# A change to a kernel

A Trainium2 kernel in Tile. Each change is traced through the code before it is run; then its result is given, and at the end why.

## The inputs

From the reference program:

~~~python
kernel_name = 'mk_perceiver_d1_seqx_r4_5a2f39'
~~~

The reference program's inputs, by name, type and shape:

~~~text
x: float32 [2, 256, 512]
ctx_2048: float32 [2, 4096, 512]
itok_BxS_0_1023: int32 [2, 256]
L0_xattn_W_kvc: float32 [512, 128]
L0_xattn_W_dq: float32 [512, 192]
L0_xattn_W_uq: float32 [192, 2048]
L0_xattn_W_qr: float32 [192, 1024]
L0_xattn_W_uk: float32 [128, 2048]
L0_xattn_W_kr: float32 [128, 64]
L0_xattn_W_uv: float32 [128, 2048]
L0_xattn_W_o: float32 [2048, 512]
L0_attn_Wq: float32 [512, 1024]
L0_attn_Wk: float32 [512, 512]
L0_attn_Wv: float32 [512, 512]
L0_attn_Wo: float32 [1024, 512]
L0_ffn_w_gate: float32 [1408, 512]
L0_ffn_w_up: float32 [1408, 512]
L0_ffn_w_down: float32 [512, 1408]
L0_ffn_up_reorder_index: int32 [512]
L0_ffn_down_reorder_index: int32 [1408]
~~~

## The kernel

This version passes the check below. Parts that the changes do not touch are left out, as marked.

~~~python
from contextlib import ExitStack
import numpy as np
import concourse.bass as bass
import concourse.tile as tile
from concourse import bass_utils, mybir
from concourse._compat import with_exitstack
F32 = mybir.dt.float32
F16 = mybir.dt.float16
BF = mybir.dt.bfloat16
I32 = mybir.dt.int32
AF = mybir.ActivationFunctionType
ALU = mybir.AluOpType
AX = mybir.AxisListType
PSUM = bass.MemoryType.PSUM
DRAM = bass.MemoryType.DRAM
B, S, D = 2, 256, 512
LK = 4096
H1, HD1, KVC, QC, RD = 16, 128, 128, 192, 64
HD = 64
FI = 1408
NW = 9
NT = B * S // 128
NM = FI // 128
WS = 64.0
IWS = 1.0 / 64.0
NEG = -1e30
SC1 = float(1.0 / np.sqrt(np.float32(HD1 + RD)))
NBUF = dict(L=2, Q=1, QA=1, M=4, R=4, OC=2, NA=2, G=3, ST=4, V=5, FA=2, FB=4, U=4)
PBUF = dict(acc=2, sc=2, tr=2, mm=2)
@with_exitstack
def tile_perceiver_block(
    ctx: ExitStack,
    tc: tile.TileContext,
    x: bass.AP,
    ctxT: bass.AP,
    ipk: bass.AP,
    seg8_in: bass.AP,
    segr_in: bass.AP,
    wdq: bass.AP,
    wuqT: bass.AP,
    wukT: bass.AP,
    wuvT: bass.AP,
    wo1: bass.AP,
    wqr: bass.AP,
    wkvp: bass.AP,
    wqkv: bass.AP,
    wo2: bass.AP,
    wgu: bass.AP,
    wd: bass.AP,
    cs_k: bass.AP,
    cpk: bass.AP,
    out: bass.AP,
):
    nc = tc.nc
    act, dve, pool, pe, sp = nc.scalar, nc.vector, nc.gpsimd, nc.tensor, nc.sync
    cst = ctx.enter_context(tc.tile_pool(name="cst", bufs=1))
    wk = ctx.enter_context(tc.tile_pool(name="wk", bufs=1))
    sm = ctx.enter_context(tc.tile_pool(name="sm", bufs=3))
    dr = ctx.enter_context(tc.tile_pool(name="dr", bufs=1, space=DRAM))
    ps = ctx.enter_context(tc.tile_pool(name="ps", bufs=2, space=PSUM))
    tab = dr.tile([B * LK, 224], F32, name="tab")
    tabs = dr.tile([B * 256, 224], F32, name="tabs")
    gd = dr.tile([NT * 128, NW, 224], F32, name="gd")
    def T(cls, shape, dt, name):
        return wk.tile(shape, dt, name=name, tag=cls, bufs=NBUF[cls])
    def P(cls, shape, dt, name):
        return ps.tile(shape, dt, name=name, tag=cls, bufs=PBUF[cls])
    def C(shape, dt, name):
        return cst.tile(shape, dt, name=name)
    def Z(shape, dt, name):
        return sm.tile(shape, dt, name=name)
    def split(hi, lo, src, scale=1.0):
        act.activation(hi, src, AF.Copy, scale=scale)
        if scale == 1.0:
            dve.tensor_sub(lo, src, hi)
        else:
            dve.scalar_tensor_tensor(lo, src, scale, hi, ALU.mult, ALU.subtract)
    def mm3(acc, ahi, alo, bhi, blo, first, last):
        pe.matmul(acc, ahi, bhi, start=first, stop=False)
        pe.matmul(acc, ahi, blo, start=False, stop=False)
        pe.matmul(acc, alo, bhi, start=False, stop=last)
    def merge(main, *fills):
        fills = [[f, n, 0.0] for f, n in fills]
        for _ in main:
            for f in fills:
                f[2] += f[1]
                while f[2] >= 1.0:
                    f[2] -= 1.0
                    next(f[0], None)
    def drain(*gens):
        for g in gens:
            for _ in g:
                pass
    seg8 = T("V", [128, 16], I32, "seg8")
    sp.dma_start(seg8, seg8_in)
    ipk_s = C([128, NT + 4 + NM], I32, "ipk_s")
    segr = T("V", [1, B * S], I32, "segr")
    sp.dma_start(segr, segr_in)
    sp.dma_start(ipk_s, ipk)
    wkvp_s = T("OC", [128, 1088], F32, "wkvp_s")
    sp.dma_start(wkvp_s, wkvp)
    cp = C([128, 840], F32, "cp")
    act.dma_start(cp, cpk)
    segq, ui, di = ipk_s[:, 0:NT], ipk_s[:, NT:NT + 4], ipk_s[:, NT + 4:NT + 4 + NM]
    ident, tri, iota = cp[:, 0:128], cp[:, 128:256], cp[:, 256:384]
    csq = cp[:, 384:640].rearrange("p (t s d) -> p t s d", t=2, s=2)
    hotf, offm = cp[:, 640:768], cp[:, 768:840]
    xs = [C([128, D], F32, f"xs{t}") for t in range(NT)]
    id16 = C([128, 128], F16, "id16")
    dve.tensor_copy(id16, ident)
    mhalf = C([128, 1], F32, "mhalf")
    pool.memset(mhalf, -0.5)
    hot = C([128, 128], BF, "hot")
    dve.tensor_copy(hot, hotf)
    segmx = C([1, 1], F32, "segmx")
    dve.tensor_reduce(segmx, segr, AX.X, ALU.max)
    nblk = C([1, 1], I32, "nblk")
    dve.tensor_scalar(nblk, segmx, 1.0 / 256.0, 0.5 + 1.0 / 512.0, ALU.mult, ALU.add)
    gi = C([128, NT], I32, "gi")
    dve.tensor_scalar(gi, segq, -8.0, 0.0, ALU.add, ALU.max)
    gis = C([128, NT], I32, "gis")
    dve.tensor_scalar(gis[:, 0:2], gi[:, 0:2], 247.0, None, ALU.min)
    dve.tensor_scalar(gis[:, 2:4], gi[:, 2:4], 247.0, 256.0, ALU.min, ALU.add)
    dve.tensor_scalar(gi[:, 2:4], gi[:, 2:4], float(LK), None, ALU.add)
    dl = T("U", [128, 16], F32, "dl")
    dve.tensor_scalar(dl, seg8, 8.0, None, ALU.min)
# ... lines 127 to 140 left out
    act.copy(wkv[:, :, 128:192], pw[:, 0:256].rearrange("p (k r) -> p k r", r=64))
    def rope(dst, src, tt, nh, a=None, b=None):
        s3 = src.rearrange("p (h d) -> p h d", d=64)
        if a is None:
# ... lines 145 to 147 left out
        b3 = b[:, 0:nh * 64].rearrange("p (h d) -> p h d", d=64)
        cos = tt[:, 0:1, :].broadcast_to([128, nh, 64])
        sin = tt[:, 1:2, :].broadcast_to([128, nh, 64])
        dve.tensor_mul(a3, s3, cos)
        dve.tensor_mul(b3[:, :, 0:32], s3[:, :, 32:64], sin[:, :, 0:32])
        dve.tensor_mul(b3[:, :, 32:64], s3[:, :, 0:32], sin[:, :, 32:64])
        pool.tensor_add(dst, a[:, 0:nh * 64], b[:, 0:nh * 64])
    def table_block(dst, b, cols, rows, room=None):
        if room is None:
            ct = T("M", [128, 4, 256], F32, "ct")
            cs = T("U", [128, 2, 2, RD], F32, "cs")
            tbs = [T("FA", [128, 224], F32, "tb") for _ in range(2)]
            ra, kf = T("V", [128, 2, 2, 64], F32, "ra"), T("FB", [128, 2, 64], F32, "kf")
        else:
            big = T(room, [128, 2112], F32, "tblk")
            ct = big[:, 0:1024].rearrange("p (k s) -> p k s", k=4)
            cs = big[:, 1024:1280].rearrange("p (a b d) -> p a b d", a=2, b=2)
            tbs = [big[:, 1280 + i * 224:1504 + i * 224] for i in range(2)]
            ra = big[:, 1728:1984].rearrange("p (a b d) -> p a b d", a=2, b=2)
            kf = big[:, 1984:2112].rearrange("p (a d) -> p a d", a=2)
        sp.dma_start(ct, ctxT[b].rearrange("(k p) s -> p k s", p=128)[:, :, cols])
        act.dma_start(cs, cs_k[cols, :, :].rearrange("(t p) s d -> p t s d", p=128))
        for kt in range(2):
            pt = P("mm", [128, 512], F32, "pt")
            for k in range(4):
                pe.matmul(pt[:, 0:192], ct[:, k, kt * 128:(kt + 1) * 128], wkv[:, k, :],
                          start=(k == 0), stop=(k == 3))
            tb = tbs[kt]
            act.copy(tb[:, 0:128], pt[:, 0:128])
            rope(kf[:, kt], pt[:, 128:192], cs[:, kt], 1, ra[:, kt, 0], ra[:, kt, 1])
            th = tb.bitcast(F16)
            dve.tensor_copy(th[:, 256:384].rearrange("p (a d) -> p a d", a=2), kf[:, kt, None, :].broadcast_to([128, 2, RD]))
            dve.tensor_sub(th[:, 384:448], kf[:, kt], th[:, 256:320])
            sp.dma_start(dst[rows(kt), :], tb)
    for b in range(B):
        table_block(tabs, b, slice(0, 256), lambda kt: slice(b * 256 + kt * 128, b * 256 + (kt + 1) * 128))
    for t in range(NT):
        sp.dma_start(xs[t], x[t * 128:(t + 1) * 128, :])
    def norm(src, dst):
        st = Z([128, 6], F32, "bn")
        dve.bn_stats(st, src)
        mv = Z([128, 2], F32, "mv")
        dve.bn_aggr(mv, st)
        ve = Z([128, 1], F32, "ve")
        dve.tensor_scalar(ve, mv[:, 1:2], 1e-5, None, ALU.add)
        rs = Z([128, 1], F32, "rs")
        pool.tensor_tensor(rs, ve, mhalf, ALU.pow)
        dve.tensor_scalar(dst, src, mv[:, 0:1], rs, ALU.subtract, ALU.mult)
    def transpose_split(src, hi, lo):
        pt = P("tr", [128, 512], F32, "ptr")
        for k in range(4):
            pe.transpose(pt[:, k * 128:(k + 1) * 128], src[:, k * 128:(k + 1) * 128], ident)
        split(hi, lo, pt.rearrange("p (k t) -> p k t", k=4))
    wql = T("Q", [128, 6, 1024], F16, "wql")
    wdqh, wdql, wqrh, wqrl = wql[:, 0], wql[:, 1], wql[:, 2:4], wql[:, 4:6]
    st = T("ST", [128, 1024], F32, "wst")
    sp.dma_start(st.rearrange("p (k c) -> p k c", k=4), wdq.rearrange("(k p) c -> p k c", p=128))
    split(wdqh, wdql, st, WS)
    qc = T("G", [128, 3, 512], F16, "qc")
    qc1h, qc1l, qc2 = qc[:, 0], qc[:, 1], qc[:, 2]
    def q_latent(b):
        pq = P("mm", [128, 512], F32, "pq")
        xhl = [T("V", [128, 2, 4, 128], F16, f"xhl{t}") for t in range(2)]
# ... lines 211 to 214 left out
        for t in range(2):
            for c in range(2):
                for k in range(4):
                    w = slice(k * 256 + c * 128, k * 256 + c * 128 + 128)
                    o = slice(c * 256 + t * 128, c * 256 + t * 128 + 128)
                    mm3(pq[:, o], wdqh[:, w], wdql[:, w], xhl[t][:, 0, k, :], xhl[t][:, 1, k, :], k == 0, k == 3)
        cc = slice(b * 256, (b + 1) * 256)
        split(qc1h[:, cc], qc1l[:, cc], pq[:, 0:256], IWS)
        act.activation(qc2[:, cc], pq[:, 256:512], AF.Copy, scale=IWS)
        dve.scalar_tensor_tensor(qc2[64:128, cc], pq[64:128, 256:512], IWS, qc2[64:128, cc], ALU.mult, ALU.subtract)
    Ahl = T("QA", [128, 2, 2, 16, 128], F16, "Ahl")
    Ah, Al = Ahl[:, 0], Ahl[:, 1]
    def a_heads(h4):
        wq_s = T("ST", [128, 4, 256], F32, "wq_s")
        sp.dma_start(wq_s, wuqT[:, h4 * 4:h4 * 4 + 4, :])
        wk_s = T("FA", [128, 4, 128], F32, "wk_s")
        sp.dma_start(wk_s, wukT[:, h4 * 4:h4 * 4 + 4, :])
        for c in range(2):
            pa = P("acc", [128, 512], F32, "pa")
            for h in range(4):
                pe.matmul(pa[:, h * 128:(h + 1) * 128], wq_s[:, h, c * 128:(c + 1) * 128], wk_s[:, h, :],
                          start=True, stop=True)
            split(Ah[:, c, h4 * 4:h4 * 4 + 4, :].rearrange("p h c -> p (h c)"),
                  Al[:, c, h4 * 4:h4 * 4 + 4, :].rearrange("p h c -> p (h c)"), pa, WS)
    for b in range(B):
        q_latent(b)
    for h4 in range(4):
        a_heads(h4)
    for k in range(2):
        st = T("ST", [128, 1024], F32, "wst")
        sp.dma_start(st, wqr[k * 128:(k + 1) * 128, :])
        split(wqrh[:, k, :], wqrl[:, k, :], st, WS)
    nb = nc.values_load(nblk[0:1, 0:1], min_val=0, max_val=LK // 256)
    def gather(src, idx):
        Gs = [T("L", [128, 2, NW * 224], F32, "Gt") for _ in range(2)]
        for t in range(NT):
            pool.indirect_dma_start(out=Gs[t // 2][:, t % 2], out_offset=None, in_=src,
                                    in_offset=bass.IndirectOffsetOnAxis(ap=idx[:, t:t + 1], axis=0))
        for t in range(NT):
            pool.dma_start(gd[t * 128:(t + 1) * 128].rearrange("p w c -> p (w c)"), Gs[t // 2][:, t % 2])
    with tc.If(nb > 1) as far:
        for b in range(B):
            table_block(tab, b, slice(0, 256), lambda kt: slice(b * LK + kt * 128, b * LK + (kt + 1) * 128), "L")
        with tc.For_i(1, nb, 1) as j:
            for b in range(B):
                table_block(tab, b, bass.ds(j * 256, 256),
                            lambda kt: bass.ds(j * 256 + b * LK + kt * 128, 128), "L")
        gather(tab, gi)
    with far.Else():
        gather(tabs, gis)
    def q_rope(tt, qs):
        c = slice(tt * 128, tt * 128 + 128)
        for n in range(2):
            w = slice(n * 512, (n + 1) * 512)
            pr = P("acc", [128, 512], F32, "pr")
            pe.matmul(pr, qc1h[:, c], wqrh[:, 0, w], start=True, stop=False)
            pe.matmul(pr, qc1l[:, c], wqrh[:, 0, w], start=False, stop=False)
            pe.matmul(pr, qc1h[:, c], wqrl[:, 0, w], start=False, stop=False)
            pe.matmul(pr, qc2[:, c], wqrh[:, 1, w], start=False, stop=False)
            pe.matmul(pr, qc2[:, c], wqrl[:, 1, w], start=False, stop=True)
            qf = T("V", [128, 512], F32, "qf")
            rope(qf, pr, csq[:, tt % 2], 8)
# ... lines 277 to 280 left out
    def q_rope_t(qs, qrS):
        for h8 in range(2):
            pt = P("tr", [128, 8, 128], F16, "ptq")
            for h in range(8):
                pe.transpose(pt[:, h, :], qs[:, h8 * 8 + h].rearrange("p a d -> p (a d)"), id16)
            act.copy(qrS[:, :, h8 * 8:h8 * 8 + 8].rearrange("p t h -> p h t"), pt)
            yield
    def q_nope(tt, qkh, qkl):
        cc = slice(tt * 128, (tt + 1) * 128)
        for h4 in range(4):
            pk = P("mm", [128, 4, 128], F32, "pk")
            for h in range(4):
                hh = h4 * 4 + h
                o = pk[:, h, :]
                pe.matmul(o, Ah[:, 0, hh, :], qc1h[:, cc], start=True, stop=False)
                pe.matmul(o, Ah[:, 0, hh, :], qc1l[:, cc], start=False, stop=False)
                pe.matmul(o, Al[:, 0, hh, :], qc1h[:, cc], start=False, stop=False)
                pe.matmul(o, Ah[:, 1, hh, :], qc2[:, cc], start=False, stop=False)
                pe.matmul(o, Al[:, 1, hh, :], qc2[:, cc], start=False, stop=True)
            split(qkh[:, :, h4 * 4:h4 * 4 + 4].rearrange("p t h -> p h t"),
                  qkl[:, :, h4 * 4:h4 * 4 + 4].rearrange("p t h -> p h t"), pk, IWS)
            yield
    Bh = T("L", [128, 16, 512], F16, "Bh")
    Bl = T("L", [128, 16, 512], F16, "Bl")
    def b_heads():
        for h2 in range(8):
            wv_s = T("FB", [128, 2, 128], F32, "wv_s")
            sp.dma_start(wv_s, wuvT[:, h2 * 2:h2 * 2 + 2, :])
            wo_s = T("NA", [128, 2, 512], F32, "wo_s")
            sp.dma_start(wo_s, wo1[:, h2 * 2:h2 * 2 + 2, :])
            for h in range(2):
                pb = P("sc", [128, 512], F32, "pb")
                pe.matmul(pb, wv_s[:, h, :], wo_s[:, h, :], start=True, stop=True)
                split(Bh[:, h2 * 2 + h, :], Bl[:, h2 * 2 + h, :], pb, WS)
            yield
    qrS = [None] * NT
    qkhl = [None] * NT
    def queries():
        qs = [None] * NT
        for tt in range(NT + 1):
            if tt < NT:
                qs[tt] = T("ST", [128, 16, 2, 64], F16, "qs")
                qkhl[tt] = T("M", [128, 2, 128, 16], F16, f"qkhl{tt}")
                yield from q_rope(tt, qs[tt])
                yield from q_nope(tt, qkhl[tt][:, 0], qkhl[tt][:, 1])
            if tt >= 1:
                qrS[tt - 1] = T("R", [128, 128, 16], F16, f"qrS{tt - 1}")
                yield from q_rope_t(qs[tt - 1], qrS[tt - 1])
    kts, nats, ocs = {}, {}, {}
    def x_keys(tt):
        gt = gd[tt * 128:(tt + 1) * 128]
        kn = T("ST", [128, 2, 128, NW], F16, "kn")
        kr = T("ST", [128, 2, 128, NW], F16, "kr")
        kt = [kn[:, 0], kn[:, 1], kr[:, 0], kr[:, 1]]
        kts[tt] = kt
        Gs = []
        for w3 in range(3):
            Gs.append(T("G", [128, 3, 224], F32, "Gp"))
            sp.dma_start(Gs[w3], gt[:, w3 * 3:w3 * 3 + 3, :])
        yield
        for w3 in range(3):
            o = slice(w3 * 3, w3 * 3 + 3)
            G = Gs[w3]
            GH = G.bitcast(F16)
            pt = P("tr", [128, 3, 128], F32, "ptk")
            for w in range(3):
                pe.transpose(pt[:, w, :], G[:, w, 0:128], ident)
            split(kt[0][:, :, o].rearrange("p q w -> p w q"), kt[1][:, :, o].rearrange("p q w -> p w q"), pt)
            pr = P("tr", [128, 2, 3, 128], F16, "ptr2")
            for a in range(2):
                for w in range(3):
                    pe.transpose(pr[:, a, w, :], GH[:, w, 256 + a * 64:384 + a * 64], id16)
            act.copy(kr[:, :, :, o].rearrange("p a q w -> p a w q"), pr)
            yield
    def x_nat(tt, half):
        nat = T("NA", [72, 8, 128], F32, "nat")
        g0 = tt * 128 + half * 64
        for q in range(8):
            sp.dma_start(nat[q * NW:(q + 1) * NW, :, :],
                         gd[g0 + q:g0 + 64:8, :, 0:128].rearrange("g w c -> w g c"))
        nats[tt, half] = nat
    def x_scores(tt, g4):
        kth, ktl, krh, krl = kts[tt]
        qh, ql, qr = qkhl[tt][:, 0], qkhl[tt][:, 1], qrS[tt]
        pc = P("sc", [128, 4, 72], F32, "pc")
        pm = slice(tt * 32, tt * 32 + 8)
        for i in range(4):
            g = g4 * 4 + i
            q = slice(g * 8, g * 8 + 8)
            f = lambda a: a[:, q, :].rearrange("p a b -> p (a b)")
            o = pc[:, i, :]
            pe.matmul(o, f(qh), f(kth), start=True, stop=False)
            pe.matmul(o, f(qh), f(ktl), start=False, stop=False)
            pe.matmul(o, f(ql), f(kth), start=False, stop=False)
            pe.matmul(o, f(qr), f(krh), start=False, stop=False)
            pe.matmul(o, f(qr)[64:128], f(krl)[64:128], start=False, stop=False)
            pe.matmul(o, hot[pm, :], mk[pm, g].rearrange("p q w -> p (q w)"), start=False, stop=True)
        mx = Z([128, 4], F32, "mx")
        su = Z([128, 4], F32, "su")
        rc = Z([128, 4], F32, "rc")
        p = T("U", [128, 4, 72], F32, "p")
        dve.tensor_reduce(mx, pc, AX.X, ALU.max)
        dve.tensor_scalar(mx, mx, -SC1, None, ALU.mult)
        for i in range(4):
            act.activation(p[:, i, :], pc[:, i, :], AF.Exp, scale=SC1, bias=mx[:, i:i + 1], accum_out=su[:, i:i + 1])
        dve.reciprocal(rc, su)
        pool.tensor_mul(p, p, rc[:, :, None].broadcast_to([128, 4, 72]))
        return p
    def x_values(tt, g4, p):
        nat = nats[tt, g4 // 2]
        och, ocl = ocs[tt][:, 0], ocs[tt][:, 1]
        pt = P("tr", [72, 4, 128], F32, "ptp")
        for i in range(4):
            pe.transpose(pt[:, i, :], p[:, i, :], ident)
        pT = T("V", [72, 4, 128], F32, "pT")
        act.copy(pT, pt)
        po = P("mm", [128, 4, 128], F32, "po")
        for i in range(4):
            pe.matmul(po[:, i, :], nat[:, (g4 % 2) * 4 + i, :], pT[:, i, :], start=True, stop=True)
        v = po.rearrange("p g (q h) -> p (g q) h", h=16)
        cols = slice(g4 * 32, (g4 + 1) * 32)
        split(och[:, :, cols].rearrange("p h t -> p t h"), ocl[:, :, cols].rearrange("p h t -> p t h"), v)
    def x_out(tt):
        och, ocl = ocs[tt][:, 0], ocs[tt][:, 1]
        acc = P("acc", [128, 512], F32, "acc")
        for h in range(16):
            mm3(acc, och[:, h, :], ocl[:, h, :], Bh[:, h, :], Bl[:, h, :], h == 0, h == 15)
            if h % 2 == 1 and h < 15:
                yield
        dve.scalar_tensor_tensor(xs[tt], acc, IWS, xs[tt], ALU.mult, ALU.add)
        yield
    def x_attn():
        po = iter(())
        pk = x_keys(0)
        drain(pk)
        for tt in range(NT):
            ocs[tt] = T("OC", [128, 2, 16, 128], F16, f"oc{tt}")
            pk = x_keys(tt + 1) if tt + 1 < NT else iter(())
            prev = None
            for g4 in range(5):
                if g4 % 2 == 0 and g4 < 4:
                    x_nat(tt, g4 // 2)
                p = x_scores(tt, g4) if g4 < 4 else None
                next(po, None)
                next(po, None)
                yield
                if prev is not None:
                    x_values(tt, g4 - 1, prev)
                if g4 >= 1:
                    next(pk, None)
                prev = p
                yield
            drain(po, pk)
            po = x_out(tt)
        for _ in po:
            yield
    def index_counts(ix, n, name):
        hi = Z([128, NM], I32, "ixh")
        lo = Z([128, NM], I32, "ixl")
        dve.tensor_scalar(hi[:, 0:n], ix, 7, None, ALU.arith_shift_right)
        dve.tensor_scalar(lo[:, 0:n], ix, 127, None, ALU.bitwise_and)
        hf = Z([128, NM], F32, "ixhf")
        lf = Z([128, NM], F32, "ixlf")
        dve.tensor_copy(hf[:, 0:n], hi[:, 0:n])
        dve.tensor_copy(lf[:, 0:n], lo[:, 0:n])
        pc = P("tr", [128, NM], F32, "pcnt")
        for a in range(n):
            oa = Z([128, NM], F16, "oa")
            ob = T("FB", [128, 128], F16, "ob")
            dve.tensor_scalar(oa[:, 0:n], iota[:, 0:n], hf[:, a:a + 1], None, ALU.is_equal)
            dve.tensor_scalar(ob, iota, lf[:, a:a + 1], None, ALU.is_equal)
            pe.matmul(pc[:, 0:n], ob, oa[:, 0:n], start=(a == 0), stop=(a == n - 1))
        cnt = C([128, n], F32, f"cnt{name}")
        dve.tensor_copy(cnt, pc[:, 0:n])
        cov = C([128, n], F32, f"cov{name}")
        dve.tensor_scalar(cov, cnt, 1.0, None, ALU.min)
        bc = C([128, n, 128], BF, f"bc{name}")
        for a0 in range(0, n, 4):
            m = min(4, n - a0)
            pb = P("tr", [128, 4, 128], F32, "pbc")
            for a in range(m):
                pe.transpose(pb[:, a, :], cov[:, a0 + a:a0 + a + 1].broadcast_to([128, 128]), ident)
            act.copy(bc[:, a0:a0 + m, :], pb[:, 0:m, :])
        return cnt, cov, bc.rearrange("p a i -> p (a i)")
    def quantize(r, w, rws, n):
        m = T("FB", [128, n], BF, "qm")
        if rws is None:
            act.activation(m, w, AF.Abs, scale=float(2 ** 20))
        else:
            k = Z([128, 1], F32, "rws20")
            dve.tensor_scalar(k, rws, float(2 ** 20), None, ALU.mult)
            act.activation(m, w, AF.Abs, scale=k)
        dve.tensor_scalar(m, m, 1.5 * 2 ** 14, None, ALU.max)
        if rws is None:
            dve.tensor_add(w, w, m)
        else:
            dve.scalar_tensor_tensor(w, w, rws, m, ALU.mult, ALU.add)
        pool.tensor_sub(r, w, m)
    def row_scale(w, mask, ws, rws):
        pool.tensor_mul(w, w, mask)
        dve.tensor_reduce(ws, w, AX.X, ALU.max, apply_absolute_value=True)
        dve.tensor_scalar(ws, ws, 1.0 / 448.0, None, ALU.mult)
        dve.reciprocal(rws, ws)
# ... lines 484 to 486 left out
    def quant_gu():
        cw["cntu"], cw["covu"], cw["mu"] = index_counts(ui, 4, "u")
        cw["cntd"], cw["covd"], cw["md"] = index_counts(di, NM, "d")
        dve.tensor_scalar(cw["cntu"], cw["cntu"], 0.25, None, ALU.mult)
        dve.tensor_scalar(cw["cntd"], cw["cntd"], 1.0 / 16.0, None, ALU.mult)
        Wq = cw["Wq"] = [T("Q", [128, 4, FI], F16, "Wq0"), None]
        w1 = T("QA", [128, 4 * FI + 2 * FI], F16, "Wq1")
        Wq[1] = w1[:, 0:4 * FI].rearrange("p (k c) -> p k c", k=4)
        cw["row"] = w1[:, 4 * FI:6 * FI].bitcast(F32)
        yield
        ws_, rr = {}, {}
        def load(m):
            w = ws_[m] = T("FA", [128, 2, D], F32, "wrow")
            pool.indirect_dma_start(out=w.rearrange("p i c -> p (i c)"), out_offset=None, in_=wgu,
                                    in_offset=bass.IndirectOffsetOnAxis(ap=di[:, m:m + 1], axis=0))
        load(0)
        load(1)
        for j in range(2 * NM + 2):
            if j >= 2:
                m, i = divmod(j - 2, 2)
                pt = P("tr", [128, 4, 128], F16, "ptw")
                for k in range(4):
                    pe.transpose(pt[:, k, :], rr[j - 2][:, k * 128:(k + 1) * 128], id16)
                act.copy(Wq[i][:, :, m * 128:(m + 1) * 128], pt)
            if j < 2 * NM:
                m, i = divmod(j, 2)
                w = ws_[m][:, i]
                ws = wsgu[:, i, m:m + 1]
                rws = Z([128, 1], F32, "rws")
                row_scale(w, cw["mu"], ws, rws)
                rr[j] = T("FB", [128, D], F16, "wr")
                quantize(rr[j], w, rws, D)
                if i == 1:
                    dve.tensor_mul(wsgu[:, 1, m:m + 1], wsgu[:, 1, m:m + 1], cw["covd"][:, m:m + 1])
                    if m + 2 < NM:
                        load(m + 2)
            yield
# ... lines 524 to 527 left out
        def flush():
            r, o, m0, m1 = pend.pop(0)
            pt = P("tr", [128, 4, 128], F16, "ptd")
            for m in range(m1 - m0):
                pe.transpose(pt[:, m, :], r[:, m * 128:(m + 1) * 128], id16)
            for m in range(m0, m1):
                act.activation(Wd[:, m, o * 128:(o + 1) * 128], pt[:, m - m0, :], AF.Copy, scale=cw["cntd"][:, m:m + 1])
# ... lines 535 to 549 left out
    def rows_bc(dst, cols):
        n = len(cols)
        pb = P("tr", [128, 512], F32, "prb")
        for i, c in enumerate(cols):
            pe.transpose(pb[:, i * 128:(i + 1) * 128], c.broadcast_to([128, 128]), ident)
        act.copy(dst, pb[:, 0:n * 128])
    Wc = {}
    def load_wqkv():
        for n in (2, 0, 1, 3):
            W = Wc[n] = T("M", [128, 2, 4, 512], F16, f"Wc{n}")
            for k in range(2):
                st = T("ST", [128, 2, 512], F32, "wst")
                sp.dma_start(st, wqkv[k * 256:(k + 1) * 256, n * 512:(n + 1) * 512].rearrange("(a p) c -> p a c", p=128))
                split(W[:, 0, k * 2:k * 2 + 2, :], W[:, 1, k * 2:k * 2 + 2, :], st, WS)
                yield
    def load_wo():
        Wo = Wc["o"] = T("L", [128, 2, 8, 512], F16, "Wo")
        for k in range(4):
            st = T("ST", [128, 2, 512], F32, "wst")
            sp.dma_start(st, wo2[k * 256:(k + 1) * 256, :].rearrange("(a p) c -> p a c", p=128))
            split(Wo[:, 0, k * 2:k * 2 + 2, :], Wo[:, 1, k * 2:k * 2 + 2, :], st, WS)
            yield
    qTs, kTs, vxs, ys = {}, {}, {}, {}
    def s_proj(b):
# ... lines 574 to 577 left out
        for t in range(2):
# ... lines 579 to 584 left out
            for n in (2, 0, 1, 3):
                W = Wc[n]
# ... lines 587 to 599 left out
                if n == 2:
                    split(kT[:, 0, :, tc_], kT[:, 1, :, tc_], pt)
                else:
                    f = lambda i: qT[:, i, n * 2:n * 2 + 2, :, tc_].rearrange("p j r t -> p (j r) t")
                    split(f(0), f(1), pt)
    def s_core(b):
        qT, kT, vx = qTs[b], kTs[b], vxs[b]
        y = ys[b] = [T("R", [128, 16, 64], F32, f"y{t}") for t in range(2)]
        prev = None
        def scores(kv):
            j, half = divmod(kv, 2)
            rows = slice(half * 64, half * 64 + 64)
            s0 = P("sc", [128, 2, 256], F32, "s0")
            s1 = P("mm", [128, 2, 128], F32, "s1")
            for kc, s_, q0 in ((0, s0, 0), (1, s1, 128)):
                kk = slice(kc * 128, kc * 128 + 128)
                mm3(s_, kT[rows, 0, j, kk], kT[rows, 1, j, kk], qT[rows, 0, j, :, q0:], qT[rows, 1, j, :, q0:], True, True)
            e = T("G", [128, 768], F32, "e")
            e0 = e[:, 0:512].rearrange("p (r t) -> p r t", r=2)
            e1 = e[:, 512:768].rearrange("p (r t) -> p r t", r=2)
            act.activation(e0, s0, AF.Tanh, scale=1.0 / 800.0)
            act.activation(e1, s1, AF.Tanh, scale=1.0 / 800.0)
            act.activation(e, e, AF.Exp, scale=50.0)
            tb_ = tri[:, None, :].broadcast_to([128, 2, 128])
            pool.tensor_mul(e0[:, :, 0:128], e0[:, :, 0:128], tb_)
            pool.tensor_mul(e1, e1, tb_)
            return e0, e1
        def values(kv, e0, e1):
            po = P("tr", [128, 2, 2, 66], F32, "po2")
            for r in range(2):
                pe.matmul(po[:, 0, r, :], e0[:, r, 0:128], vx[:, 0, kv, :], start=True, stop=True)
                pe.matmul(po[:, 1, r, :], e0[:, r, 128:256], vx[:, 0, kv, :], start=True, stop=False)
                pe.matmul(po[:, 1, r, :], e1[:, r, :], vx[:, 1, kv, :], start=False, stop=True)
            rc = Z([128, 2, 2], F32, "rc2")
            dve.reciprocal(rc, po[:, :, :, 64])
            for t in range(2):
                dve.tensor_mul(y[t][:, kv * 2:kv * 2 + 2, :], po[:, t, :, 0:64], rc[:, t, :, None].broadcast_to([128, 2, 64]))
# ... lines 637 to 643 left out
    def s_out(b):
        Wo = Wc["o"]
        for t in range(2):
# ... lines 647 to 655 left out
            for c in range(8):
                mm3(acc, yT[:, 0, c, :], yT[:, 1, c, :], Wo[:, 0, c, :], Wo[:, 1, c, :], c == 0, c == 7)
                if c % 2 == 1:
                    yield
            dve.scalar_tensor_tensor(xs[b * 2 + t], acc, IWS, xs[b * 2 + t], ALU.mult, ALU.add)
    def ffn(b):
        Wq, Wd = cw["Wq"], cw["Wd"]
        sx = Z([128, 2], F32, "sx")
        fp = T("ST", [128, 1024], F32, "fp")
        qx = fp[:, 0:512].bitcast(F16).rearrange("p (k t) -> p k t", k=4)
        sxb, mx = fp[:, 512:768], fp[:, 768:1024]
        for t in range(2):
            xn = T("V", [128, D], F32, "xn3")
            norm(xs[b * 2 + t], xn)
            rsx = Z([128, 1], F32, "rsx")
            row_scale(xn, cw["mu"], sx[:, t:t + 1], rsx)
            r = T("FB", [128, D], F16, "xr")
            quantize(r, xn, rsx, D)
            yield
            pt = P("tr", [128, 4, 128], F16, "ptx")
            for k in range(4):
                pe.transpose(pt[:, k, :], r[:, k * 128:(k + 1) * 128], id16)
            dve.tensor_tensor(qx[:, :, t * 128:(t + 1) * 128], pt, cw["cntu"][:, :, None].broadcast_to([128, 4, 128]), ALU.mult)
            yield
        sx4 = Z([128, 2], F32, "sx4")
        dve.tensor_scalar(sx4, sx, 4.0, None, ALU.mult)
        rows_bc(sxb, [sx4[:, t:t + 1] for t in range(2)])
        tT = [T("M", [128, 6, 256], F32, f"tT{i}") for i in range(2)]
        for m in range(NM):
            pg = P("mm", [128, 2, 256], F32, "pg")
            for i in range(2):
# ... lines 687 to 694 left out
            if m in (5, NM - 1):
                red = tT[m // 6][:, 0:m % 6 + 1, :].rearrange("p m t -> p t m")
                if m == 5:
                    dve.tensor_reduce(mx, red, AX.X, ALU.max, apply_absolute_value=True)
                else:
                    m2 = T("U", [128, 256], F32, "tmx2")
                    dve.tensor_reduce(m2, red, AX.X, ALU.max, apply_absolute_value=True)
                    dve.tensor_tensor(mx, mx, m2, ALU.max)
            yield
        pm = P("tr", [128, 2, 128], F32, "pm")
        for t in range(2):
            pe.transpose(pm[:, t, :], mx[:, t * 128:(t + 1) * 128], ident)
        stt = Z([128, 2], F32, "stt")
        dve.tensor_reduce(stt, pm, AX.X, ALU.max, apply_absolute_value=True)
        dve.tensor_scalar(stt, stt, 1.0 / 448.0, None, ALU.mult)
        rst = Z([128, 2], F32, "rst")
        dve.reciprocal(rst, stt)
        rsb = T("G", [128, 256], F32, "rsb")
        rows_bc(rsb, [rst[:, t:t + 1] for t in range(2)])
        yield
        qt = T("OC", [128, NM, 256], F16, "qtT")
        for m0 in range(0, NM, 2):
            n = min(2, NM - m0)
            v = T("V", [128, 2, 256], F32, "qv")
            dve.tensor_tensor(v[:, 0:n], tT[m0 // 6][:, m0 % 6:m0 % 6 + n, :], rsb[:, None, :].broadcast_to([128, n, 256]), ALU.mult)
            quantize(qt[:, m0:m0 + n, :].rearrange("p m t -> p (m t)"), v[:, 0:n].rearrange("p m t -> p (m t)"), None, n * 256)
            yield
        wsdb = cw["wsdb"]
        for t in range(2):
            acc = P("acc", [128, 512], F32, "accd")
            for m in range(NM):
                pe.matmul(acc, qt[:, m, t * 128:(t + 1) * 128], Wd[:, m, :], start=(m == 0), stop=(m == NM - 1))
            fs = Z([128, 1], F32, "fs")
            dve.tensor_tensor(fs, stt[:, t:t + 1], sx[:, t:t + 1], ALU.mult)
            dve.tensor_scalar(fs, fs, 32.0, None, ALU.mult)
            o = T("V", [128, D], F32, "ob")
            dve.scalar_tensor_tensor(o, acc, fs, wsdb, ALU.mult, ALU.mult)
            dve.tensor_add(o, o, xs[b * 2 + t])
            sp.dma_start(out[(b * 2 + t) * 128:(b * 2 + t + 1) * 128, :], o)
            yield
    qs_, bh = queries(), b_heads()
    for _ in range(12):
        next(qs_)
    merge(qs_, (bh, 0.5))
    drain(bh)
    qgu = quant_gu()
    wqg = load_wqkv()
    merge(x_attn(), (qgu, 0.5))
    drain(qgu)
    drain(wqg)
    qd, wog = quant_d(), load_wo()
    merge(s_proj(0), (wog, 0.5))
    drain(wog)
    merge(s_core(0), (s_proj(1), 0.6), (qd, 0.7))
    drain(qd)
    cw["wsdb"] = mkt[:, 0:512]
    rows_bc(cw["wsdb"], [wsd[:, o:o + 1] for o in range(4)])
    f0, f1, o0 = ffn(0), ffn(1), s_out(0)
    next(o0)
    merge(s_core(1), (o0, 0.7))
    drain(o0)
    merge(s_out(1), (f0, 1.0))
    merge(f0, (f1, 0.5))
    drain(f0, f1)
def layout(i):
    c = np.ascontiguousarray
    i = {k: np.asarray(v) for k, v in i.items()}
    f = np.float32
    a = {}
    a["x"] = c(i["x"]).reshape(B * S, D)
    a["ctxT"] = c(np.transpose(i["ctx_2048"], (0, 2, 1)))
    seg = i["itok_BxS_0_1023"].reshape(B * S)
    u, d = i["L0_ffn_up_reorder_index"], i["L0_ffn_down_reorder_index"]
    a["ipk"] = c(np.concatenate([seg.reshape(NT, 128).T, u.reshape(4, 128).T, d.reshape(NM, 128).T], 1))
    s8 = np.zeros((NT, 32, 16), seg.dtype)
    s8[:, :8] = seg.reshape(NT, 16, 8).transpose(0, 2, 1)
    a["seg8"] = s8.reshape(128, 16)
    a["segr"] = seg.reshape(1, B * S)
    w = i["L0_xattn_W_dq"]
    a["wdq"] = c(np.concatenate([w, w[:, 128:192]], 1))
    w = i["L0_xattn_W_uq"].reshape(QC, H1, HD1).transpose(2, 1, 0)
    a["wuqT"] = c(np.concatenate([w, w[:, :, 128:192]], 2))
    a["wukT"] = c(i["L0_xattn_W_uk"].reshape(KVC, H1, HD1).transpose(2, 1, 0))
    a["wuvT"] = c(i["L0_xattn_W_uv"].reshape(KVC, H1, HD1).transpose(2, 1, 0))
    a["wo1"] = c(i["L0_xattn_W_o"].reshape(H1, HD1, D).transpose(1, 0, 2))
    w = i["L0_xattn_W_qr"]
    a["wqr"] = c(np.concatenate([w, w[128:192]], 0))
    w = i["L0_xattn_W_kvc"]
    a["wkvp"] = c(np.concatenate([w.T, w.reshape(4, 128, KVC).transpose(1, 0, 2).reshape(128, 512),
                                  i["L0_xattn_W_kr"]], 1))
    head = np.array([4 * j + 2 * half + r for j in range(4) for r in range(2) for half in range(2)])
    cols = (head[:, None] * HD + np.arange(HD)[None, :]).reshape(-1)
    a["wqkv"] = c(np.concatenate([i["L0_attn_Wq"][:, cols], i["L0_attn_Wk"], i["L0_attn_Wv"]], 1))
    a["wo2"] = c(i["L0_attn_Wo"])
    a["wgu"] = c(np.concatenate([i["L0_ffn_w_gate"], i["L0_ffn_w_up"]], 1))
    a["wd"] = c(i["L0_ffn_w_down"])
    inv = f(1.0) / np.power(f(10000.0), np.arange(32, dtype=f) / f(32)).astype(f)
    ang = np.arange(LK, dtype=f)[:, None] * inv[None, :]
    cos, sin = np.cos(ang).astype(f), np.sin(ang).astype(f)
    cs = np.stack([np.concatenate([cos, cos], 1), np.concatenate([-sin, sin], 1)], 1)
    a["cs_k"] = c(cs)
    cp = np.zeros((128, 840), f)
# ... lines 797 to 805 left out
def kernel(**inputs):
# ... lines 807 to 811 left out
    for name, a in layout(inputs).items():
        arrays[f"in_{name}"] = a
        args.append(nc.dram_tensor(f"in_{name}", a.shape, mybir.dt.from_np(a.dtype), kind="ExternalInput").ap())
    args.append(nc.dram_tensor("out_0", (B * S, D), F32, kind="ExternalOutput").ap())
# ... lines 816 to 820 left out
~~~

## The check

Each version is built for the chip and then run in the instruction-level simulator with its race detector on. The run must end, and the outputs must be finite and agree with the reference within bounds. A version can fail by a data race, a semaphore race, a deadlock, NaN or inf, wrong values, a read of memory that it has not written, or a refusal by the build. The simulator fills memory that was never written with NaN and refuses most reads of bytes that still belong to an earlier tile. Tile gives a tile its slot at its first write; tiles of one tag take their slots in the order in which the code first writes them, while other ready work may be reordered; a deadlock over slots is found when the kernel is built.

## Change 1, to the kernel above

~~~diff
--- before.py
+++ after.py
@@ -25,7 +25,7 @@
 IWS = 1.0 / 64.0
 NEG = -1e30
 SC1 = float(1.0 / np.sqrt(np.float32(HD1 + RD)))
-NBUF = dict(L=2, Q=1, QA=1, M=4, R=4, OC=2, NA=2, G=3, ST=4, V=5, FA=2, FB=4, U=4)
+NBUF = dict(L=2, Q=1, QA=1, M=4, R=4, OC=2, NA=2, G=1, ST=6, V=4, FA=2, FB=4, U=5)
 PBUF = dict(acc=2, sc=2, tr=2, mm=2)
 @with_exitstack
 def tile_perceiver_block(
@@ -37,8 +37,7 @@
     seg8_in: bass.AP,
     segr_in: bass.AP,
     wdq: bass.AP,
-    wuqT: bass.AP,
-    wukT: bass.AP,
+    wuqk: bass.AP,
     wuvT: bass.AP,
     wo1: bass.AP,
     wqr: bass.AP,
@@ -60,7 +59,7 @@
     ps = ctx.enter_context(tc.tile_pool(name="ps", bufs=2, space=PSUM))
     tab = dr.tile([B * LK, 224], F32, name="tab")
     tabs = dr.tile([B * 256, 224], F32, name="tabs")
-    gd = dr.tile([NT * 128, NW, 224], F32, name="gd")
+    gd = dr.tile([NT * 128, NW, KVC], F32, name="gd")
     def T(cls, shape, dt, name):
         return wk.tile(shape, dt, name=name, tag=cls, bufs=NBUF[cls])
     def P(cls, shape, dt, name):
@@ -99,12 +98,14 @@
     sp.dma_start(ipk_s, ipk)
     wkvp_s = T("OC", [128, 1088], F32, "wkvp_s")
     sp.dma_start(wkvp_s, wkvp)
-    cp = C([128, 840], F32, "cp")
-    act.dma_start(cp, cpk)
+    cp = C([128, 640], F32, "cp")
+    act.dma_start(cp, cpk[:, 0:640])
+    cp2 = T("U", [128, 200], F32, "cp2")
+    act.dma_start(cp2, cpk[:, 640:840])
     segq, ui, di = ipk_s[:, 0:NT], ipk_s[:, NT:NT + 4], ipk_s[:, NT + 4:NT + 4 + NM]
     ident, tri, iota = cp[:, 0:128], cp[:, 128:256], cp[:, 256:384]
     csq = cp[:, 384:640].rearrange("p (t s d) -> p t s d", t=2, s=2)
-    hotf, offm = cp[:, 640:768], cp[:, 768:840]
+    hotf, offm = cp2[:, 0:128], cp2[:, 128:200]
     xs = [C([128, D], F32, f"xs{t}") for t in range(NT)]
     id16 = C([128, 128], F16, "id16")
     dve.tensor_copy(id16, ident)
@@ -159,12 +160,12 @@
             tbs = [T("FA", [128, 224], F32, "tb") for _ in range(2)]
             ra, kf = T("V", [128, 2, 2, 64], F32, "ra"), T("FB", [128, 2, 64], F32, "kf")
         else:
-            big = T(room, [128, 2112], F32, "tblk")
+            big = T(room, [128, 1984], F32, "tblk")
             ct = big[:, 0:1024].rearrange("p (k s) -> p k s", k=4)
             cs = big[:, 1024:1280].rearrange("p (a b d) -> p a b d", a=2, b=2)
             tbs = [big[:, 1280 + i * 224:1504 + i * 224] for i in range(2)]
-            ra = big[:, 1728:1984].rearrange("p (a b d) -> p a b d", a=2, b=2)
-            kf = big[:, 1984:2112].rearrange("p (a d) -> p a d", a=2)
+            ra = big[:, None, 1728:1856].rearrange("p o (b d) -> p o b d", b=2).broadcast_to([128, 2, 2, 64])
+            kf = big[:, 1856:1984].rearrange("p (a d) -> p a d", a=2)
         sp.dma_start(ct, ctxT[b].rearrange("(k p) s -> p k s", p=128)[:, :, cols])
         act.dma_start(cs, cs_k[cols, :, :].rearrange("(t p) s d -> p t s d", p=128))
         for kt in range(2):
@@ -200,8 +201,8 @@
         split(hi, lo, pt.rearrange("p (k t) -> p k t", k=4))
     wql = T("Q", [128, 6, 1024], F16, "wql")
     wdqh, wdql, wqrh, wqrl = wql[:, 0], wql[:, 1], wql[:, 2:4], wql[:, 4:6]
-    st = T("ST", [128, 1024], F32, "wst")
-    sp.dma_start(st.rearrange("p (k c) -> p k c", k=4), wdq.rearrange("(k p) c -> p k c", p=128))
+    st = T("R", [128, 1024], F32, "wst")
+    act.dma_start(st.rearrange("p (k c) -> p k c", k=4), wdq.rearrange("(k p) c -> p k c", p=128))
     split(wdqh, wdql, st, WS)
     qc = T("G", [128, 3, 512], F16, "qc")
     qc1h, qc1l, qc2 = qc[:, 0], qc[:, 1], qc[:, 2]
@@ -225,10 +226,10 @@
     Ahl = T("QA", [128, 2, 2, 16, 128], F16, "Ahl")
     Ah, Al = Ahl[:, 0], Ahl[:, 1]
     def a_heads(h4):
-        wq_s = T("ST", [128, 4, 256], F32, "wq_s")
-        sp.dma_start(wq_s, wuqT[:, h4 * 4:h4 * 4 + 4, :])
-        wk_s = T("FA", [128, 4, 128], F32, "wk_s")
-        sp.dma_start(wk_s, wukT[:, h4 * 4:h4 * 4 + 4, :])
+        wqk = T("M", [128, 4, 384], F32, "wqk")
+        sp.dma_start(wqk[:, :, 0:320], wuqk[:, h4 * 4:h4 * 4 + 4, :])
+        pool.tensor_copy(wqk[:, :, 320:384], wqk[:, :, 256:320])
+        wq_s, wk_s = wqk[:, :, 128:384], wqk[:, :, 0:128]
         for c in range(2):
             pa = P("acc", [128, 512], F32, "pa")
             for h in range(4):
@@ -241,24 +242,25 @@
     for h4 in range(4):
         a_heads(h4)
     for k in range(2):
-        st = T("ST", [128, 1024], F32, "wst")
+        st = T("R", [128, 1024], F32, "wst")
         sp.dma_start(st, wqr[k * 128:(k + 1) * 128, :])
         split(wqrh[:, k, :], wqrl[:, k, :], st, WS)
     nb = nc.values_load(nblk[0:1, 0:1], min_val=0, max_val=LK // 256)
+    Gs = [T("L", [128, 2, NW, 224], F32, "Gt") for _ in range(2)]
+    Gts = [Gs[t // 2][:, t % 2] for t in range(NT)]
     def gather(src, idx):
-        Gs = [T("L", [128, 2, NW * 224], F32, "Gt") for _ in range(2)]
         for t in range(NT):
-            pool.indirect_dma_start(out=Gs[t // 2][:, t % 2], out_offset=None, in_=src,
+            pool.indirect_dma_start(out=Gts[t].rearrange("p w c -> p (w c)"), out_offset=None, in_=src,
                                     in_offset=bass.IndirectOffsetOnAxis(ap=idx[:, t:t + 1], axis=0))
         for t in range(NT):
-            pool.dma_start(gd[t * 128:(t + 1) * 128].rearrange("p w c -> p (w c)"), Gs[t // 2][:, t % 2])
+            pool.dma_start(gd[t * 128:(t + 1) * 128], Gts[t][:, :, 0:KVC])
     with tc.If(nb > 1) as far:
         for b in range(B):
-            table_block(tab, b, slice(0, 256), lambda kt: slice(b * LK + kt * 128, b * LK + (kt + 1) * 128), "L")
+            table_block(tab, b, slice(0, 256), lambda kt: slice(b * LK + kt * 128, b * LK + (kt + 1) * 128), "M")
         with tc.For_i(1, nb, 1) as j:
             for b in range(B):
                 table_block(tab, b, bass.ds(j * 256, 256),
-                            lambda kt: bass.ds(j * 256 + b * LK + kt * 128, 128), "L")
+                            lambda kt: bass.ds(j * 256 + b * LK + kt * 128, 128), "M")
         gather(tab, gi)
     with far.Else():
         gather(tabs, gis)
@@ -300,18 +302,27 @@
             split(qkh[:, :, h4 * 4:h4 * 4 + 4].rearrange("p t h -> p h t"),
                   qkl[:, :, h4 * 4:h4 * 4 + 4].rearrange("p t h -> p h t"), pk, IWS)
             yield
-    Bh = T("L", [128, 16, 512], F16, "Bh")
-    Bl = T("L", [128, 16, 512], F16, "Bl")
-    def b_heads():
-        for h2 in range(8):
-            wv_s = T("FB", [128, 2, 128], F32, "wv_s")
-            sp.dma_start(wv_s, wuvT[:, h2 * 2:h2 * 2 + 2, :])
-            wo_s = T("NA", [128, 2, 512], F32, "wo_s")
-            sp.dma_start(wo_s, wo1[:, h2 * 2:h2 * 2 + 2, :])
-            for h in range(2):
-                pb = P("sc", [128, 512], F32, "pb")
-                pe.matmul(pb, wv_s[:, h, :], wo_s[:, h, :], start=True, stop=True)
-                split(Bh[:, h2 * 2 + h, :], Bl[:, h2 * 2 + h, :], pb, WS)
+    Bs = [None, None]
+    def b_heads(part):
+        Bs[part] = T("L", [128, 2, 8, 512], F16, f"B{part}")
+        Bh, Bl = Bs[part][:, 0], Bs[part][:, 1]
+        ws = {}
+        def load(h):
+            hh = part * 8 + h
+            if h % 2 == 0:
+                ws["v"] = T("U", [128, 2, 128], F32, "wv_s")
+                sp.dma_start(ws["v"], wuvT[:, hh:hh + 2, :])
+            w = T("V", [128, 512], F32, "wo_s")
+            sp.dma_start(w, wo1[:, hh, :])
+            ws[h] = ws["v"][:, h % 2], w
+        load(0)
+        load(1)
+        for h in range(8):
+            pb = P("sc", [128, 512], F32, "pb")
+            pe.matmul(pb, ws[h][0], ws[h][1], start=True, stop=True)
+            if h + 2 < 8:
+                load(h + 2)
+            split(Bh[:, h, :], Bl[:, h, :], pb, WS)
             yield
     qrS = [None] * NT
     qkhl = [None] * NT
@@ -328,19 +339,13 @@
                 yield from q_rope_t(qs[tt - 1], qrS[tt - 1])
     kts, nats, ocs = {}, {}, {}
     def x_keys(tt):
-        gt = gd[tt * 128:(tt + 1) * 128]
         kn = T("ST", [128, 2, 128, NW], F16, "kn")
         kr = T("ST", [128, 2, 128, NW], F16, "kr")
         kt = [kn[:, 0], kn[:, 1], kr[:, 0], kr[:, 1]]
         kts[tt] = kt
-        Gs = []
-        for w3 in range(3):
-            Gs.append(T("G", [128, 3, 224], F32, "Gp"))
-            sp.dma_start(Gs[w3], gt[:, w3 * 3:w3 * 3 + 3, :])
-        yield
         for w3 in range(3):
             o = slice(w3 * 3, w3 * 3 + 3)
-            G = Gs[w3]
+            G = Gts[tt][:, o, :]
             GH = G.bitcast(F16)
             pt = P("tr", [128, 3, 128], F32, "ptk")
             for w in range(3):
@@ -357,7 +362,7 @@
         g0 = tt * 128 + half * 64
         for q in range(8):
             sp.dma_start(nat[q * NW:(q + 1) * NW, :, :],
-                         gd[g0 + q:g0 + 64:8, :, 0:128].rearrange("g w c -> w g c"))
+                         gd[g0 + q:g0 + 64:8].rearrange("g w c -> w g c"))
         nats[tt, half] = nat
     def x_scores(tt, g4):
         kth, ktl, krh, krl = kts[tt]
@@ -404,43 +409,51 @@
         och, ocl = ocs[tt][:, 0], ocs[tt][:, 1]
         acc = P("acc", [128, 512], F32, "acc")
         for h in range(16):
-            mm3(acc, och[:, h, :], ocl[:, h, :], Bh[:, h, :], Bl[:, h, :], h == 0, h == 15)
+            Bp = Bs[h // 8]
+            mm3(acc, och[:, h, :], ocl[:, h, :], Bp[:, 0, h % 8, :], Bp[:, 1, h % 8, :], h == 0, h == 15)
             if h % 2 == 1 and h < 15:
                 yield
         dve.scalar_tensor_tensor(xs[tt], acc, IWS, xs[tt], ALU.mult, ALU.add)
         yield
     def x_attn():
-        po = iter(())
-        pk = x_keys(0)
-        drain(pk)
+        bh = [b_heads(0), b_heads(1)]
+        for tt in range(3):
+            drain(x_keys(tt))
+        x_nat(0, 0)
+        po, pk = iter(()), iter(())
         for tt in range(NT):
             ocs[tt] = T("OC", [128, 2, 16, 128], F16, f"oc{tt}")
-            pk = x_keys(tt + 1) if tt + 1 < NT else iter(())
             prev = None
+            if tt == 1:
+                pk = x_keys(3)
             for g4 in range(5):
-                if g4 % 2 == 0 and g4 < 4:
-                    x_nat(tt, g4 // 2)
                 p = x_scores(tt, g4) if g4 < 4 else None
+                drain(pk)
+                if tt < 2:
+                    next(bh[tt], None)
+                    next(bh[tt], None)
                 next(po, None)
                 next(po, None)
                 yield
                 if prev is not None:
                     x_values(tt, g4 - 1, prev)
-                if g4 >= 1:
-                    next(pk, None)
+                if g4 == 0:
+                    x_nat(tt, 1)
+                if g4 == 2 and tt + 1 < NT:
+                    x_nat(tt + 1, 0)
                 prev = p
                 yield
-            drain(po, pk)
+            drain(po)
             po = x_out(tt)
         for _ in po:
             yield
     def index_counts(ix, n, name):
-        hi = Z([128, NM], I32, "ixh")
-        lo = Z([128, NM], I32, "ixl")
+        hi = sm.tile([128, NM], I32, name="ixh", bufs=1)
+        lo = sm.tile([128, NM], I32, name="ixl", bufs=1)
         dve.tensor_scalar(hi[:, 0:n], ix, 7, None, ALU.arith_shift_right)
         dve.tensor_scalar(lo[:, 0:n], ix, 127, None, ALU.bitwise_and)
-        hf = Z([128, NM], F32, "ixhf")
-        lf = Z([128, NM], F32, "ixlf")
+        hf = sm.tile([128, NM], F32, name="ixhf", bufs=1)
+        lf = sm.tile([128, NM], F32, name="ixlf", bufs=1)
         dve.tensor_copy(hf[:, 0:n], hi[:, 0:n])
         dve.tensor_copy(lf[:, 0:n], lo[:, 0:n])
         pc = P("tr", [128, NM], F32, "pcnt")
@@ -614,7 +627,7 @@
             for kc, s_, q0 in ((0, s0, 0), (1, s1, 128)):
                 kk = slice(kc * 128, kc * 128 + 128)
                 mm3(s_, kT[rows, 0, j, kk], kT[rows, 1, j, kk], qT[rows, 0, j, :, q0:], qT[rows, 1, j, :, q0:], True, True)
-            e = T("G", [128, 768], F32, "e")
+            e = T("ST", [128, 768], F32, "e")
             e0 = e[:, 0:512].rearrange("p (r t) -> p r t", r=2)
             e1 = e[:, 512:768].rearrange("p (r t) -> p r t", r=2)
             act.activation(e0, s0, AF.Tanh, scale=1.0 / 800.0)
@@ -669,7 +682,7 @@
             norm(xs[b * 2 + t], xn)
             rsx = Z([128, 1], F32, "rsx")
             row_scale(xn, cw["mu"], sx[:, t:t + 1], rsx)
-            r = T("FB", [128, D], F16, "xr")
+            r = T("V", [128, D], F16, "xr")
             quantize(r, xn, rsx, D)
             yield
             pt = P("tr", [128, 4, 128], F16, "ptx")
@@ -709,7 +722,7 @@
         dve.tensor_scalar(stt, stt, 1.0 / 448.0, None, ALU.mult)
         rst = Z([128, 2], F32, "rst")
         dve.reciprocal(rst, stt)
-        rsb = T("G", [128, 256], F32, "rsb")
+        rsb = sxb
         rows_bc(rsb, [rst[:, t:t + 1] for t in range(2)])
         yield
         qt = T("OC", [128, NM, 256], F16, "qtT")
@@ -732,11 +745,7 @@
             dve.tensor_add(o, o, xs[b * 2 + t])
             sp.dma_start(out[(b * 2 + t) * 128:(b * 2 + t + 1) * 128, :], o)
             yield
-    qs_, bh = queries(), b_heads()
-    for _ in range(12):
-        next(qs_)
-    merge(qs_, (bh, 0.5))
-    drain(bh)
+    drain(queries())
     qgu = quant_gu()
     wqg = load_wqkv()
     merge(x_attn(), (qgu, 0.5))
@@ -773,8 +782,7 @@
     w = i["L0_xattn_W_dq"]
     a["wdq"] = c(np.concatenate([w, w[:, 128:192]], 1))
     w = i["L0_xattn_W_uq"].reshape(QC, H1, HD1).transpose(2, 1, 0)
-    a["wuqT"] = c(np.concatenate([w, w[:, :, 128:192]], 2))
-    a["wukT"] = c(i["L0_xattn_W_uk"].reshape(KVC, H1, HD1).transpose(2, 1, 0))
+    a["wuqk"] = c(np.concatenate([i["L0_xattn_W_uk"].reshape(KVC, H1, HD1).transpose(2, 1, 0), w], 2))
     a["wuvT"] = c(i["L0_xattn_W_uv"].reshape(KVC, H1, HD1).transpose(2, 1, 0))
     a["wo1"] = c(i["L0_xattn_W_o"].reshape(H1, HD1, D).transpose(1, 0, 2))
     w = i["L0_xattn_W_qr"]
~~~

### Trace

1. Hunks, in order.
- `NBUF`: G 3→1, ST 4→6, V 5→4, U 4→5.
- `wuqT`, `wukT` become `wuqk`; `gd` holds 128 columns.
- `cp` 640 columns, `cp2` in U.
- `big` 1984 columns, `ra` shared over `kt`.
- `wst` stagings move to R.
- `a_heads` uses one `wqk` tile in M, plus a Pool copy.
- `Gs` (L) allocated before `tc.If`; far tables use M.
- `b_heads(part)` takes an L tile `B{part}`, loads in U and V.
- `x_keys` reads `Gts` directly; `x_nat` reads the narrow `gd`.
- `x_out` reads `Bs`; `x_attn` reordered.
- `index_counts` small tiles `bufs=1`.
- `e` to ST, `xr` to V, `rsb = sxb`.
- Driver drains `queries()` alone; `layout` builds `wuqk`.

2. `wqk` columns. `wuqk` is uk (128) then uq (192), 320 in all. The DMA fills 0:320, so uq 0:192 sits at 128:320. The copy puts 256:320 (uq 128:192) at 320:384. `wq_s = wqk[:, :, 128:384]` is uq followed by uq 128:192, as the old `wuqT` was. The Pool copy is SBUF to SBUF on the same partitions, disjoint columns. Correct.

3. `big` layout. `tbs` end at 1504+224 = 1728, `ra` 1728:1856, `kf` 1856:1984. `ra[:, kt, 0]` indexes away the zero-step axis, so both `kt` name the same 64 columns; Tile sees the overlap inside one tile and orders them. Lines 145 to 147 of `rope` are left out.

4. Space per partition. M: `big` is 7936 B, under `Wc` at 8192 B, so M stays 4×8192. L: `Gs` 2×9×224×4 = 16128 B, `Bs` 16384 B, unchanged. G: the old largest tile was 3072 B ×3 = 9216; now only `qc` in the printed lines, 3072 (−6144). ST: `kn` 2×128×9×2 = 4608 B, two more slots (+9216). V: 2048 B, one fewer (−2048). U: `p` 1152 B, one more (+1152). `cp` −800. NA: `nat` is still 4096 B. The small tiles save a few hundred bytes. Net about +0.8 KiB; the total cannot be formed, because tiles in `s_proj` and `quant_d` are left out.

5. Is `Gs` written on both branches before `x_keys` reads it? `gather` runs in the `If` and in the `Else`, each filling `Gts[0..3]`. `GH[:, w, 256 + a*64 : 384 + a*64]` reads halves 256:448, all written in `table_block`. How Tile treats a tile made outside a conditional and first written inside it, the Trainium skill does not say; this stays an open build risk. M inside the `If`: the four `wqk` are dead after `a_heads`, and `qkhl` comes later.

6. L slots (2). Order in the printed lines: `Gs[0]`, `Gs[1]`, `B0`, `B1`, `Wo`. `B0` needs `Gs[0]` freed: its readers are `x_keys(0)`, `x_keys(1)` and the `gd` stores, all traced before tt=0. `B1` is first written at tt=1, g4=0, after `drain(pk)` finishes `x_keys(3)`, the last reader of `Gs[1]`. `bh[tt]` gets 2 steps × 5 = 10 ≥ 8, so it completes. At tt=1, `po = x_out(0)` advances two heads per step: h 0..3 at g4=0, 4..7 at g4=1, 8..11 at g4=2. `B1` heads 0..1 exist after g4=0, 0..5 after g4=2, 0..7 after g4=3, where h 12..15 are read. Writes precede reads.

7. ST slots (6). `x_keys(0..2)` hold six tiles; the `qs` tiles are dead after `queries`. `x_keys(3)` at tt=1 needs two slots: `kn0`, `kr0` were last read by `x_scores(0, 3)`. Free. `load_wqkv` takes ST only after `x_attn`. In `s_core`, `e` lives two at a time, well inside six.

8. U slots (5) and V slots (4) in `x_attn`. U live at g4=1: `p0`, `p1`, and two or three `wv_s`. Steps h=0,1: loads v(0,1), v(2,3). h=2,3 at g4=1: v(0,1) dead, v(4,5) loaded; live are `p0`, `p1`, v(2,3), v(4,5): four. `cp2` holds one more only until `offm` is consumed; that use is in lines 127 to 140, left out. Even then the count is five. V: `wo_s` for h+1 and h+2 plus `pT`: three or four at most. `q_latent` holds `xhl0`, `xhl1` with lines 211 to 214 left out; `seg8`, `segr` are read early.

9. PSUM tag sc (2). At g4: `pc`, then two `pb`. The second `pb` waits for `pc` or the first `pb` to be released; `pc` is released by the reduce and Exp, traced earlier and needing only `mx`, `su` and a U slot. No cycle forms there.

10. NA slots (2). nat(0,0), nat(0,1) at g4=0. `x_values(tt, g4-1)` reads `nats[tt, (g4-1)//2]`: half 0 at g4=1,2, half 1 at g4=3,4. `x_nat(tt+1, 0)` comes at g4=2 after the last half-0 read. Next tile, g4=0: `x_nat(tt+1, 1)` follows the last read of nat(tt,1). Two live at most.

11. R slots (4). The three `wst` die at their splits, before `qrS`. Size 4096 B equals `qrS`.

12. Removed block: the `Gp` loads and first `yield` of `x_keys`. Their role of ordering after the gather passes to the direct reads of `Gs`, tracked as tile accesses. `gd` still orders `x_nat` after the Pool stores.

13. `index_counts` with `bufs=1`: the "u" call's last read of `hf`, `lf` precedes the "d" call's writes in code order. One slot each serves.

14. `rsb = sxb`. `rows_bc(sxb, sx4...)` writes the input scale; its readers lie in lines 687 to 694 of the `m` loop, left out, and that loop ends before `rows_bc(rsb, ...)`. The printed tail uses `sx`, not `sxb`. Each `ffn(b)` has its own `fp`. The overwrite is a tracked write-after-read; `mx` at 768:1024 is untouched.

15. V in `ffn`: `xn` and `xr` both take V now. `xn` dies in `quantize`; `xr` survives one `yield`. `merge(s_out(1), (f0, 1.0))` adds tiles from left-out lines 647 to 655. `merge(f0, (f1, 0.5))`: f0's `qv` or `ob` do not cross a yield, f1 holds `xn`, `xr`: three at most. G with one slot: `qc` is last read in `q_nope`; no other printed G tile remains.

16. M with `queries()` drained alone: four `qkhl`, four slots, `wqk` and `tblk` dead. `Wc` follows after `x_attn`. `quant_gu` needs Q and QA, released once `queries` ends.

17. Weighing. No printed line gives a certain fault. Possible ones, by order met: SBUF overflow from the +0.8 KiB, a build objection or slot deadlock over `Gs` first written inside two branches, and V at four slots in left-out code. The riskiest new access is `x_keys` reading `Gts` after the conditional, closed by `gather` standing in both branches; `B1` is closed by `drain(pk)` preceding `next(bh[tt], None)`. The forecast is a pass.

Verdict before the run: it passes the check (chance of passing: 60 in 100).

### Result

The version passed the check.

## Why change 1 passed

A near version read memory that it had not written, or went out of bounds:

~~~text
RuntimeError: Attempt to read data for sbuf tensor B1_1926 (id: 233) accessed memory that's potentially conflicting with
  - Gt_467 (line 64, id: 74)
~~~

From that version to this one:

~~~diff
--- before.py
+++ after.py
@@ -432,4 +432,5 @@
                 if tt < 2:
                     next(bh[tt], None)
+                    next(bh[tt], None)
                 next(po, None)
                 next(po, None)
@@ -441,11 +442,7 @@
                 if g4 == 2 and tt + 1 < NT:
                     x_nat(tt + 1, 0)
-                if tt < 2 and g4 != 4:
-                    next(bh[tt], None)
                 prev = p
                 yield
-            drain(pk, po)
-            if tt < 2:
-                drain(bh[tt])
+            drain(po)
             po = x_out(tt)
         for _ in po:
~~~

The easiest place to break was `x_out` reading `B1` while `b_heads(1)` is still filling it. The rule comes from the code and the check: Tile orders a read only after writes traced before it, and the simulator refuses most reads of bytes still belonging to an earlier tile. `B1` takes an L slot that a `Gt` tile held.

At tt=1, `po = x_out(0)` moves two steps per g4, two heads per step: heads 0..3, 4..7, 8..11, 12..15 at g4=0..3. Heads 8..11 are `B1` heads 0..3; heads 12..15 are `B1` heads 4..7. With two `next(bh[tt], None)` ahead of `next(po, None)`, `B1` has 6 heads written at g4=2 (4 needed) and 8 at g4=3 (8 needed). The margin at g4=3 is zero.

The near version had one step ahead of `next(po, None)` and one after, under `if tt < 2 and g4 != 4:`. Before the reads it had 2×g4+1 heads: 5 at g4=2, enough, and 7 at g4=3. Head 15 reads `Bp[:, 0, 7, :]` before `split(Bh[:, h, :], ...)` for h=7 is traced, so those bytes still belong to `Gt`. That fits the message naming `B1_1926` against `Gt_467`. By the count the unwritten head is `B1` head 7; the message does not name it. The chip was not run.

The trace in hindsight. Step 6 decided it, counting `B1` heads 0..5 at g4=2 and 0..7 at g4=3. Its "advances two heads per step" holds per `next(po, None)`; each g4 covers four. Step 17 credited `B1` to `drain(pk)` coming first; the near version shows the doubled `next(bh[tt], None)` is the tight line.

The pass settles the SBUF total (step 4), `Gs` written inside both branches (step 5) and V at four slots. Steps 3, 8, 14 and 15 rested on left-out lines.

To carry over. When a producer generator and its consumer are interleaved by `next` calls, count per trip how many slices are traced as written before each read, including the last trip, where the margin here was zero.
